# A change to a kernel

A Trainium2 kernel in raw Bass. Each change is traced through the code before it is run; then its result is given, and at the end why.

## The inputs

The reference program's inputs, by name, type and shape:

~~~text
L0_attn_hidden_states: float32 [4, 256, 256]
L0_attn_w_qkv: float32 [768, 256]
L0_attn_q_norm_w: float32 [256]
L0_attn_k_norm_w: float32 [256]
L0_attn_w_o: float32 [256, 256]
L0_ffn_w_up_q: int32 [1024, 256]
L0_ffn_w_up_scale: float32 [1024, 4]
L0_ffn_b_up: float32 [1024]
L0_ffn_w_up_lora_a: float32 [256, 16]
L0_ffn_w_up_lora_b: float32 [16, 1024]
L0_ffn_w_down_q: int32 [256, 1024]
L0_ffn_w_down_scale: float32 [256, 16]
L0_ffn_b_down: float32 [256]
L0_ffn_w_down_lora_a: float32 [1024, 16]
L0_ffn_w_down_lora_b: float32 [16, 256]
L1_attn_W_xproj: float32 [160, 256]
L1_attn_b_xproj: float32 [160]
L1_attn_W_dt: float32 [256, 128]
L1_attn_b_dt: float32 [256]
L1_attn_A_log: float32 [256, 16]
L1_ffn_ln1_w: float32 [256]
L1_ffn_ln2_w: float32 [256]
L1_ffn_Wq: float32 [256, 4096]
L1_ffn_Wk: float32 [256, 512]
L1_ffn_Wv: float32 [256, 512]
L1_ffn_Wo: float32 [4096, 256]
L1_ffn_Wr: float32 [256, 32]
L1_ffn_expert_bias: float32 [32]
L1_ffn_Wg: float32 [32, 256, 128]
L1_ffn_Wu: float32 [32, 256, 128]
L1_ffn_Wd: float32 [32, 128, 256]
L1_ffn_Wsg: float32 [256, 128]
L1_ffn_Wsu: float32 [256, 128]
L1_ffn_Wsd: float32 [128, 256]
~~~

## The kernel

This version passes the check below. Parts that the changes do not touch are left out, as marked.

~~~python
from contextlib import ExitStack
import numpy as np
import concourse.bass as bass
from concourse import mybir
F32 = mybir.dt.float32
F32R = mybir.dt.float32r
BF16 = mybir.dt.bfloat16
I32 = mybir.dt.int32
ALU = mybir.AluOpType
ACT = mybir.ActivationFunctionType
AX = mybir.AxisListType
ds = bass.ds
P = 128
B, S, D = 4, 256, 256
T = B * S
NT = T // P
KD = D // P
HALF = T // 2
TH = NT // 2
MASKED = -1e30
# ... lines 21 to 27 left out
NE, TOPK, FI = 32, 8, 128
class Count:
    def __init__(self, eng, sem):
        self.eng, self.sem, self.n = eng, sem, 0
    def add(self, ins):
        ins.then_inc(self.sem, 1)
        self.n += 1
    def settle(self):
        self.eng.wait_ge(self.sem, self.n)
def f(ap):
    return ap.bitcast(F32)
def product(pe, out, lhs, rhs, start=True, stop=True, shared=False):
    (lh, ll), (rh, rl) = lhs, rhs
    pe.matmul(out, ll, rh, start=start, stop=False, skip_group_check=shared)
    pe.matmul(out, lh, rl, start=False, stop=False, skip_group_check=shared)
    return pe.matmul(out, lh, rh, start=False, stop=stop, skip_group_check=shared)
class Norm:
    def __init__(self, core, tag, sb, eps, weight=None, twice=None, rms=False, plain=None, z=None):
        self.c, self.eps, self.weight, self.twice, self.rms, self.plain, self.z = core, eps, weight, twice, rms, plain, z
        sem = core.sem
        self.own = sem(f"{tag}_stats_written")
# ... lines 49 to 51 left out
        core.norm_vars, core.norms = core.norm_vars + rounds, core.norms + 1
# ... lines 53 to 59 left out
    def vector(self, dve, x, arrived=None, meanwhile=None):
        own = self.count = Count(dve, self.own)
        halves = [slice(h * TH, (h + 1) * TH) for h in range(2)]
        for h, ts in enumerate(halves):
# ... lines 64 to 67 left out
            for t in range(h * TH, (h + 1) * TH):
                dve.wait_ge(self.own, own.n - TH + 1)
# ... lines 70 to 110 left out
    def low(self, dve):
        for n, (half, k) in enumerate((h, k) for h in range(2) for k in range(KD)):
# ... lines 113 to 117 left out
            elif self.weight is not None:
                dve.scalar_tensor_tensor(self.c.xt_l[:, k, cols], bank, self.weight[:, k:k + 1],
                                         f(self.c.xt_h[:, k, cols]), ALU.mult, ALU.subtract).then_inc(self.lo_ready, 1)
            else:
                dve.tensor_tensor(self.c.xt_l[:, k, cols], bank, f(self.c.xt_h[:, k, cols]),
                                  ALU.subtract).then_inc(self.lo_ready, 1)
    def gpsimd(self, pool):
        for n in range(2 if self.twice is None else 4):
# ... lines 126 to 128 left out
            pool.tensor_tensor(to[:, ts], src[:, ts], self.c.neg_half[:, 0:TH], ALU.pow).then_inc(self.rstd_ready, 1)
# ... lines 130 to 137 left out
    def scalar(self, act):
        for n, (half, k) in enumerate((h, k) for h in range(2) for k in range(KD)):
            act.wait_ge(self.turned, 2 * self.norms_before + half + 1)
            cols = slice(half * HALF, half * HALF + HALF)
            scale = 1.0 if self.weight is None else self.weight[:, k:k + 1]
            act.activation(self.c.xt_h[:, k, cols], self.c.psum[:, 2 * half + k, :], ACT.Copy,
                           scale=scale).then_inc(self.hi_ready, 1)
    def ready(self, eng, half, k=KD - 1):
        eng.wait_ge(self.lo_ready, 2 * KD * self.norms_before + KD * half + k + 1)
class Core:
# ... lines 148 to 154 left out
        self.psum = ctx.enter_context(nc.psum_tensor("psum", [P, 8, 512], F32))
# ... lines 156 to 166 left out
    def xt(self, k, cols):
        return self.xt_h[:, k, cols], self.xt_l[:, k, cols]
def windowed_attention(core, x_in, w_qkv_t, q_norm_w, k_norm_w, w_o_t, consts, ffn):
    nc, sem, psum = core.nc, core.sem, core.psum
# ... lines 171 to 176 left out
    with scope:
        norm = Norm(core, "ln0", sb, 1e-5)
# ... lines 179 to 205 left out
        loaded_c = sem("a_constants_loaded")
# ... lines 207 to 291 left out
        def run(does):
            for kind, *what in schedule():
                if kind in does:
                    does[kind](*what)
# ... lines 296 to 311 left out
        with nc.Block() as block:
            @block.sync
            def _(sp):
                for t in range(NT):
                    sp.dma_start(core.x[:, t, :], x_in[t * P:(t + 1) * P, :]).then_inc(loaded_x[t // TH], 16)
                sp.dma_start(core.ident[:], consts["ident"]).then_inc(loaded_c, 16)
                sp.dma_start(cos_raw[:], consts["cos0"].rearrange("(t p) n -> p t n", p=P)).then_inc(loaded_c, 16)
                sp.dma_start(sin_raw[:], consts["sin0"].rearrange("(t p) n -> p t n", p=P)).then_inc(loaded_c, 16)
                for n, w in enumerate((q_norm_w, k_norm_w)):
                    sp.dma_start(norm_w[:, n, :], w.rearrange("(a n) -> a n", a=1).to_broadcast([P, D]))\
                        .then_inc(loaded_c, 16)
                sp.dma_start(mask[:], consts["window_mask"]).then_inc(loaded_c, 16)
                sp.dma_start(core.ident_bf[:], consts["ident_bf"]).then_inc(loaded_c, 16)
# ... lines 325 to 389 left out
            def _(pool):
# ... lines 391 to 393 left out
                pool.tensor_tensor(w_l[:], w_raw[:], f(w_h[:]), ALU.subtract).then_inc(w_ready, 1)
# ... lines 395 to 398 left out
                pool.tensor_tensor(wo_l[:], wo_raw[:], f(wo_h[:]), ALU.subtract).then_inc(w_ready, 1)
# ... lines 400 to 416 left out
            def _(dve):
                norm.vector(dve, core.x, [(loaded_x[h], 16 * TH) for h in range(2)])
                own = norm.count
                dve.wait_ge(loaded_c, 16 * 7)
# ... lines 421 to 432 left out
                def qkv(t):
# ... lines 434 to 444 left out
                    dve.tensor_scalar(msq[:, cols], sumsq[:, cols], 1.0 / D, 1e-6, ALU.mult, ALU.add).then_inc(msq_ready, 1)
                def split(t):
                    for n in range(2):
# ... lines 448 to 451 left out
                        dve.tensor_tensor(to, src, f(hi), ALU.subtract).then_inc(parts_lo, 1)
# ... lines 453 to 462 left out
                def peak(quad, u):
                    dve.wait_ge(scored, 3 * quad + u + 1)
                    n = 4 if u == 0 else 2
                    dve.tensor_reduce(neg_max[:, quad % 2, u, 0:n],
                                      psum[:, score_bank(quad, u), :].rearrange("p (h n) -> p h n", h=n),
                                      AX.X, ALU.max, negate=True).then_inc(max_ready, 1)
# ... lines 469 to 475 left out
                def normalise(g):
# ... lines 477 to 481 left out
                    dve.reciprocal(rden[:], bank[:, :, :, HD0]).then_inc(rden_ready, 1)
# ... lines 483 to 485 left out
                    dve.tensor_tensor(to, bank[:, :, :, 0:HD0], scale, ALU.mult).then_inc(attn_done, 1)
                def turn_o(b):
                    dve.wait_ge(o_hi, b + 1)
                    at = (slice(None), slice(None), slice(b * S, (b + 1) * S))
                    dve.tensor_tensor(core.xt_l[at], psum[:, proj_bank("turn_o", b), :].rearrange("p (k n) -> p k n", k=KD),
                                      f(core.xt_h[at]), ALU.subtract).then_inc(o_lo, 1)
# ... lines 492 to 499 left out
            def _(pe):
                pe.wait_ge(loaded_c, 16 * 7)
# ... lines 502 to 591 left out
class FfnWeights:
# ... lines 593 to 601 left out
    def load(self, sp):
        for (q_t, scale_t), q, s in zip(self.given, (self.up_q, self.down_q), (self.up_s, self.down_s)):
            sp.dma_start(q.bitcast(I32), q_t.rearrange("(k p) n -> p k n", p=P)).then_inc(self.loaded, 16)
            blocks = P // self.BLOCK
            for n in range(scale_t.shape[0]):
                k, h = n // blocks, n % blocks
                sp.dma_start(s[h * self.BLOCK:(h + 1) * self.BLOCK, k, :],
                             scale_t[n:n + 1, :].to_broadcast([self.BLOCK, s.shape[2]])).then_inc(self.loaded, 16)
    def dequantize(self, pool, n):
# ... lines 611 to 618 left out
        pool.tensor_tensor(scale[:, at], q[:, at], scale[:, at], ALU.mult).then_inc(self.scaled, 1)
def quantized_ffn(core, ffn, b_up, up_lora_a_t, up_lora_b, b_down, down_lora_a_t, down_lora_b):
    nc, sem, psum = core.nc, core.sem, core.psum
    UPC = FF // 512
    scope, sb = core.stage()
    with scope:
        norm = Norm(core, "ln1", sb, 1e-5)
# ... lines 626 to 648 left out
        UPB, DOWNB = (4, 5, 6, 7), (0, 1, 2, 3)
        with nc.Block() as block:
# ... lines 651 to 656 left out
            def _(act):
# ... lines 658 to 667 left out
                for n in range(2 * KF):
# ... lines 669 to 672 left out
                    act.activation(act_f[:, n % 4, :], psum[:, UPB[n % 4], :], ACT.Relu,
                                   bias=bias_up[:, m:m + 1]).then_inc(relu_done, 1)
            @block.gpsimd
            def _(pool):
                norm.gpsimd(pool)
                pool.wait_ge(w_hi, 1)
                pool.tensor_tensor(up_l[:], up_s, f(up_h[:]), ALU.subtract).then_inc(w_lo, 1)
                pool.wait_ge(w_hi, 2)
                pool.tensor_tensor(down_l[:], down_s, f(down_h[:]), ALU.subtract).then_inc(w_lo, 1)
                for n in range(2 * KF):
                    pool.wait_ge(a_hi, n + 1)
                    pool.tensor_tensor(act_l[:, n % KF, :], act_f[:, n % 4, :], f(act_h[:, n % KF, :]),
                                       ALU.subtract).then_inc(a_lo, 1)
# ... lines 686 to 711 left out
            def _(pe):
# ... lines 713 to 726 left out
                for c in range(2):
# ... lines 728 to 740 left out
                    for t in range(c * TH, (c + 1) * TH):
# ... lines 742 to 744 left out
                        for m in range(KF):
                            if t % TH == 0:
                                pe.wait_ge(a_lo, c * KF + m + 1)
                            ins = product(pe, psum[:, DOWNB[t % 4], 0:D], (act_h[:, m, cols], act_l[:, m, cols]),
                                          (down_h[:, m, :], down_l[:, m, :]), m == 0, m == KF - 1)
                        ins.then_inc(down_done, 1)
def selective_scan(core, w_xproj_t, b_xproj, w_dt_t, b_dt, a_log, b_rows, attention):
    nc, sem, psum = core.nc, core.sem, core.psum
# ... lines 753 to 757 left out
    with scope:
        norm_f = sb("xn_f", [P, KD, T], F32)
        norm = Norm(core, "ln2", sb, 1e-5, plain=norm_f)
# ... lines 761 to 781 left out
        scaled = sb("scaled", [P, 4, TH, P], F32)
# ... lines 783 to 813 left out
        def weighed(eng, i):
            by_vector = (i + 1) // SHARE
            if on_vector(i):
                eng.wait_ge(c_scaled_v, by_vector)
            else:
                eng.wait_ge(c_scaled, i + 1 - by_vector)
        with nc.Block() as block:
            @block.sync
            def _(sp):
                with nc.allow_non_contiguous_dma(reason="biases"):
                    for to, given in (
# ... lines 825 to 828 left out
                            (bias_c[:], b_xproj[DR + NS:].rearrange("(a n) -> a n", a=1).to_broadcast([P, NS])),
# ... lines 830 to 835 left out
                for n in range(NS):
                    if n >= BBUF:
                        sp.wait_ge(driven, KD * (n - BBUF + 1))
                    sp.dma_start(b_all[:, n % BBUF, :], b_rows[n:n + 1, :].to_broadcast([P, T]))\
# ... lines 840 to 842 left out
            def _(pool):
                norm.gpsimd(pool)
# ... lines 845 to 848 left out
                own.settle()
                own.add(pool.tensor_tensor(wx_l[:], wx_raw[:, :, 0:DR], f(wx_h[:]), ALU.subtract))
                pool.tensor_tensor(wdt_l[:], wdt_raw[:], f(wdt_h[:]), ALU.subtract).then_inc(w_ready, 1)
                for half in range(2):
                    for k in range(KD):
                        cols = slice(half * HALF, (half + 1) * HALF)
                        norm.ready(pool, half, k)
                        pool.tensor_tensor(core.xt_l[:, k, cols], norm_f[:, k, cols], f(core.xt_h[:, k, cols]),
                                           ALU.subtract).then_inc(split, 1)
                for c in range(2):
                    pool.wait_ge(r_hi, c + 1)
                    cols = slice(c * HALF, (c + 1) * HALF)
                    pool.tensor_tensor(dtr_l[:, cols], dtr_f[:, cols], f(dtr_h[:, cols]), ALU.subtract).then_inc(r_lo, 1)
                for at in range(STEPS):
# ... lines 863 to 868 left out
                    pool.tensor_tensor(drive[:, k, :], u[:, k, :], b_all[:, n % BBUF, :], ALU.mult).then_inc(driven, 1)
            @block.scalar
            def _(act):
                norm.scalar(act)
                act.wait_ge(loaded, 16 * 7)
                for c in range(2):
                    act.wait_ge(b_done, c + 1)
                    act.activation(b_f[:, c * HALF:(c + 1) * HALF], psum[0:NS, BB[c], :], ACT.Identity,
                                   bias=bias_b[:]).then_inc(b_out, 1)
                for c in range(2):
                    act.wait_ge(r_done, c + 1)
                    act.activation(dtr_f[:, c * HALF:(c + 1) * HALF], psum[:, RB[c], :], ACT.Identity,
                                   bias=bias_r[:]).then_inc(r_out, 1)
                for k in range(KD):
                    act.wait_ge(dt_done, k + 1)
                    z = psum[:, 2 * k:2 * k + 2, :]
                    act.activation(t1[:, k, :].rearrange("p (c n) -> p c n", c=2), z, ACT.Abs,
                                   bias=bias_dt[:, k:k + 1]).then_inc(soft, 1)
# ... lines 887 to 890 left out
                for k in range(KD):
                    act.wait_ge(soft, KD + k + 1)
                    act.activation(t2[:, k, :], t1[:, k, :], ACT.Ln, bias=1.0).then_inc(soft, 1)
# ... lines 894 to 905 left out
                def weigh(i):
# ... lines 907 to 910 left out
                    for t in range(TH):
                        ins = act.activation(scaled[:, i % 4, t, :], psum[:, TURNB + i % 2, t * P:(t + 1) * P], ACT.Copy,
                                             scale=c_cols[:, half * TH + t, n:n + 1])
# ... lines 914 to 922 left out
            def _(dve):
                norm.vector(dve, core.x)
                own = norm.count
                dve.wait_ge(c_done, 1)
                dve.tensor_tensor(c_cols[:], psum[:, CB, 0:NT * NS].rearrange("p (t n) -> p t n", t=NT),
                                  bias_c[:].rearrange("p (t n) -> p t n", t=1).to_broadcast([P, NT, NS]), ALU.add)\
                    .then_inc(c_ready, 1)
                for c in range(2):
                    cols = slice(c * HALF, (c + 1) * HALF)
# ... lines 932 to 934 left out
                dve.tensor_scalar(a_neg[:], a_neg[:], -1.0, None, ALU.mult).then_inc(a_ready, 1)
                dve.wait_ge(soft, 2 * KD)
                for k in range(KD):
                    own.add(dve.tensor_scalar(dt[:, k, :], t1[:, k, :], 1.0, 1.0, ALU.add, ALU.subtract))
                own.settle()
                own.add(dve.tensor_tensor(u[:], t1[:], dt[:], ALU.subtract))
                own.settle()
# ... lines 942 to 944 left out
                own.settle()
# ... lines 946 to 949 left out
                own.settle()
                for k in range(KD):
                    dve.wait_ge(soft, 2 * KD + k + 1)
                    own.add(dve.tensor_tensor(dt[:, k, :], t2[:, k, :], u[:, k, :], ALU.add))
                    own.settle()
                    dve.tensor_tensor(u[:, k, :], dt[:, k, :], norm_f[:, k, :], ALU.mult).then_inc(dt_ready, 1)
                def scan(i):
                    n, k, half = part(i)
                    cols = slice(half * HALF, (half + 1) * HALF)
# ... lines 959 to 962 left out
                    dve.tensor_tensor_scan(h[:, k, cols], psum[:, DECAYB + i % 2, :], drive[:, k, cols],
                                           0.0, ALU.mult, ALU.add).then_inc(scanned, 1)
                def weigh(i):
# ... lines 966 to 969 left out
                    dve.tensor_tensor(scaled[:, i % 4, :, :], psum[:, TURNB + i % 2, :].rearrange("p (t d) -> p t d", t=TH),
                                      c_cols[:, half * TH:(half + 1) * TH, n:n + 1].to_broadcast([P, TH, P]), ALU.mult)\
# ... lines 972 to 978 left out
                for k in range(KD):
                    dve.wait_ge(summed, PARTS - 2 * (KD - 1 - k))
                    for c in range(2):
                        x = core.x[:, c * TH:(c + 1) * TH, k * P:(k + 1) * P]
                        own.add(dve.tensor_tensor(x, psum[:, YB[k] + c, :].rearrange("p (t n) -> p t n", t=TH), x,
                                                  ALU.add))
                own.settle()
            @block.tensor
            def _(pe):
                norm.tensor(pe)
                pe.wait_ge(loaded, 16 * 7)
                for c in range(2):
                    norm.ready(pe, c)
# ... lines 992 to 1001 left out
                for c in range(2):
                    pe.wait_ge(split, KD * (c + 1))
                    cols = slice(c * HALF, (c + 1) * HALF)
                    for k in range(KD):
                        ins = product(pe, psum[:, RB[c], :], (wx_h[:, k, :], wx_l[:, k, :]), core.xt(k, cols),
# ... lines 1007 to 1010 left out
                for k in range(KD):
                    for c in range(2):
                        cols = slice(c * HALF, (c + 1) * HALF)
                        ins = product(pe, psum[:, DTB[2 * k + c], :], (wdt_h[:, k * P:(k + 1) * P], wdt_l[:, k * P:(k + 1) * P]),
                                      (dtr_h[:, cols], dtr_l[:, cols]))
                    ins.then_inc(dt_done, 1)
                def turn(i):
# ... lines 1018 to 1021 left out
                    for t in range(TH):
# ... lines 1023 to 1025 left out
                def add(i):
                    n, k, half = part(i)
                    weighed(pe, i)
                    pe.matmul(psum[:, YB[k] + half, :], core.ident[:], scaled[:, i % 4, :, :],
                              start=n == 0, stop=n == NS - 1, skip_group_check=True).then_inc(summed, 1)
# ... lines 1031 to 1049 left out
def causal_attention(core, z, ln1_w, weights_in, consts):
    nc, sem, psum = core.nc, core.sem, core.psum
# ... lines 1052 to 1054 left out
    with scope:
        ln_w = sb("ln1_w", [P, KD], F32)
        norm = Norm(core, "ln3", sb, 1e-5, weight=ln_w, twice=1e-5, z=z)
# ... lines 1058 to 1080 left out
        loaded_c = sem("d_constants_loaded")
# ... lines 1082 to 1116 left out
        def known(value, limit):
            return isinstance(value, int) and value < limit
# ... lines 1119 to 1124 left out
        def weight_piece(n):
            if n < 2 * KD:
                return wq_h, wq_l, wq_raw, n // 2, 1, slice(n % 2 * PIECE, (n % 2 + 1) * PIECE)
            if n == 2 * KD:
                return wkv_h, wkv_l, wkv_raw, 0, KD, slice(0, 2 * HD1)
            return wo_h, wo_l, wo_raw, 2 * (n - 2 * KD - 1), 2, slice(0, D)
# ... lines 1131 to 1164 left out
        def run(eng, does):
            def all_of(work):
                for kind, *what in work:
                    if kind in does:
                        does[kind](*what)
            all_of([*FIRST, *schedule(0, 0, 4, False)])
            with eng.Fori(0, KVH1 - 1) as g:
                all_of(schedule(g, 4, STEPS + 4, False))
            all_of(schedule(KVH1 - 1, 4, STEPS + 4, True))
        with nc.Block() as block:
            @block.sync
            def _(sp):
                with nc.allow_non_contiguous_dma(reason="a norm's weights"):
                    sp.dma_start(ln_w[:], ln1_w.rearrange("(k p) -> p k", p=P)).then_inc(loaded_c, 16)
                for n, name in enumerate(("cos1", "sin1")):
                    sp.dma_start(tables[:, 1, n, :, :], consts[name].rearrange("(t p) n -> p t n", p=P))\
                        .then_inc(loaded_c, 16)
                sp.dma_start(mask[:], consts["causal_mask"]).then_inc(loaded_c, 16)
# ... lines 1183 to 1186 left out
            def _(act):
# ... lines 1188 to 1195 left out
                act.wait_ge(loaded_c, 16 * 4)
                norm.scalar(act)
# ... lines 1198 to 1211 left out
                def softmax(g, s):
                    act.wait_ge(max_ready, STEPS * g + (s + 1))
                    for i, cols in enumerate((slice(0, P), slice(P, BANDS))):
                        act.activation(prob[:, s % 4, cols], psum[:, SCOREB[s % 2], cols], ACT.Exp,
                                       bias=neg_max[:, s % 2, i:i + 1],
# ... lines 1217 to 1224 left out
                run(act, dict(turn_q=turn_q, turn_k=turn_k, kv=kv, softmax=softmax, turn_probs=turn_probs, values=values,
                              weights=weights))
            @block.gpsimd
            def _(pool):
                def weights(g, piece):
# ... lines 1230 to 1233 left out
                    ins = pool.tensor_tensor(lo[:, where, cols], src, f(hi[:, where, cols]), ALU.subtract)
# ... lines 1235 to 1238 left out
                norm.gpsimd(pool)
# ... lines 1240 to 1248 left out
                def kv(g, b):
# ... lines 1250 to 1252 left out
                    cols = slice(0, 2 * HD1)
                    pool.tensor_tensor(kr[:].rearrange("p t n -> p (t n)"), part_a[:, slot, cols], part_b[:, slot, cols],
                                       ALU.add).then_inc(roped, 1)
                def softmax(g, s):
                    pool.wait_ge(rden_ready, STEPS * g + (s + 1))
                    for i, cols in enumerate((slice(0, P), slice(P, BANDS))):
                        at = prob[:, s % 4, cols]
                        ins = pool.tensor_tensor(at, at, rden[:, s % 4, i:i + 1].to_broadcast([P, (i + 1) * P]), ALU.mult)
                    ins.then_inc(p_normed, 1)
                run(pool, dict(q=q, kv=kv, softmax=softmax, weights=weights))
            @block.vector
            def _(dve):
                norm.vector(dve, core.x)
                dve.wait_ge(loaded_c, 16 * 4)
                dve.tensor_scalar(tables[:, 0], tables[:, 1], HD1 ** -0.5, None, ALU.mult).then_inc(tables_own, 1)
                dve.wait_ge(tables_own, 1)
                def rope(slot, src, kind, t, heads):
                    cos, sin = ((tables[:, kind, n, t:t + 1, :] if t is not None else tables[:, kind, n, :, :])
                                .to_broadcast([P, heads, HD1]) for n in range(2))
                    a, b = (x[:, slot, 0:heads * HD1].rearrange("p (h n) -> p h n", h=heads) for x in (part_a, part_b))
                    dve.tensor_tensor(a, src, cos, ALU.mult)
                    for c in range(2):
                        lo, hi = slice(c * HD1 // 2, (c + 1) * HD1 // 2), slice((1 - c) * HD1 // 2, (2 - c) * HD1 // 2)
                        ins = dve.tensor_tensor(b[:, :, lo], src[:, :, hi], sin[:, :, lo], ALU.mult)
# ... lines 1277 to 1284 left out
                def kv(g, b):
# ... lines 1286 to 1290 left out
                    dve.tensor_tensor(v_l[:, b % 2, :], bank[:, 0, HD1:], f(v_h[:, b % 2, :]), ALU.subtract)
                    rope(kv_index(0, b) % 2, bank[:, :, 0:HD1], 1, None, 2).then_inc(parts, 1)
                def turn_q(g, m, c):
# ... lines 1294 to 1296 left out
                    dve.tensor_tensor(q_l[:, m % 2, 2 * c:2 * c + 2, :], bank[:, :, 1, :], f(at),
                                      ALU.subtract).then_inc(qk_lo, 1)
                def turn_k(g, b):
                    dve.wait_ge(qk_hi, k_turn_index(g, b) + 1)
                    dve.tensor_tensor(k_l[:, b % 2, :], psum[:, TURNB, 0:S], f(k_h[:, b % 2, :]),
                                      ALU.subtract).then_inc(qk_lo, 1)
                def peak(g, s):
                    dve.wait_ge(scored, STEPS * g + (s + 1))
                    at = psum[:, SCOREB[s % 2], :].rearrange("p (c n) -> p c n", c=2)[:, :, 0:P]
                    dve.tensor_tensor(at, at, mask[:].rearrange("p (c n) -> p c n", c=1).to_broadcast([P, 2, P]),
                                      ALU.add).then_inc(masked, 1)
                    dve.wait_ge(masked, STEPS * g + (s + 1))
                    for i, cols in enumerate((slice(0, P), slice(P, BANDS))):
                        ins = dve.tensor_reduce(neg_max[:, s % 2, i:i + 1], psum[:, SCOREB[s % 2], cols], AX.X, ALU.max,
                                                negate=True)
                    ins.then_inc(max_ready, 1)
                def turn_probs(g, s):
                    dve.wait_ge(p_hi, STEPS * g + (s + 1))
                    dve.tensor_tensor(pt_l[:, s % 2, :], psum[:, PTURNB, 0:S], f(pt_h[:, s % 2, :]),
                                      ALU.subtract).then_inc(p_lo, 1)
                def softmax(g, s):
                    dve.wait_ge(exp_done, 2 * STEPS * g + (2 * s + 2 + 4))
                    dve.reciprocal(rden[:, s % 4, :], sums[:, s % 2, :]).then_inc(rden_ready, 1)
                def values(g, s):
                    dve.wait_ge(o_hi, STEPS * g + (s + 1))
                    dve.tensor_tensor(ot_l[:, s % 2, :], psum[:, PVB, 0:S], f(ot_h[:, s % 2, :]),
                                      ALU.subtract).then_inc(o_lo, 1)
# ... lines 1324 to 1332 left out
                run(dve, dict(q=q, kv=kv, turn_q=turn_q, turn_k=turn_k, peak=peak, turn_probs=turn_probs,
                              softmax=softmax, values=values, project_out=project_out))
            @block.tensor
            def _(pe):
                norm.tensor(pe)
                for half in range(2):
                    norm.ready(pe, half)
# ... lines 1340 to 1343 left out
                def q(g, m, i):
# ... lines 1345 to 1351 left out
                    for k in range(KD):
                        where = ds((g & 1) * KD + k, 1)
                        cols = slice((m % 2) * QC, (m % 2 + 1) * QC)
                        ins = product(pe, bank, core.xt(k, slice(b * S + i * P, b * S + (i + 1) * P)),
# ... lines 1356 to 1361 left out
                def kv(g, b):
# ... lines 1363 to 1366 left out
                    for i in range(2):
                        for k in range(KD):
                            where = ds((g & 1) * KD + k, 1)
                            ins = product(pe, psum[:, PROJB[0], i * 2 * HD1:(i + 1) * 2 * HD1],
                                          core.xt(k, slice(b * S + i * P, b * S + (i + 1) * P)),
# ... lines 1372 to 1391 left out
                def scores(g, s):
# ... lines 1393 to 1400 left out
                    ins = product(pe, second, (q_h[:, m % 2, h % QB, :], q_l[:, m % 2, h % QB, :]),
# ... lines 1402 to 1410 left out
                def values(g, s):
# ... lines 1412 to 1414 left out
                    product(pe, psum[:, PVB, 0:S], (v_h[:, b % 2, :], v_l[:, b % 2, :]),
# ... lines 1416 to 1418 left out
                def project_out(g, s):
# ... lines 1420 to 1426 left out
                    for i in range(2):
                        ins = product(pe, psum[:, WOB, i * D:(i + 1) * D],
# ... lines 1429 to 1432 left out
                run(pe, dict(q=q, kv=kv, turn_q=turn_q, turn_k=turn_k, scores=scores, turn_probs=turn_probs,
                             values=values, project_out=project_out))
def experts(core, z, ln2_w, w_router, bias, w_gate, w_up, w_down, shared_gate, shared_up, shared_down, out):
    nc, sem, psum = core.nc, core.sem, core.psum
    scope, sb = core.stage()
    SHARED = NE
    with scope:
        ln_w = sb("ln2_w", [P, KD], F32)
        norm = Norm(core, "ln4", sb, 1e-5, weight=ln_w, rms=True)
        wr_raw = sb("wr_raw", [P, KD, NE], F32)
        wr_h, wr_l = (sb(f"wr_{n}", [P, KD, NE], F32R) for n in "hl")
        bias_sb = sb("bias_sb", [P, NE], F32)
        score = sb("score", [P, NT, NE], F32)
        biased = sb("biased", [P, NT, NE], F32)
        top = sb("top", [P, NT, TOPK], F32)
        rest = sb("rest", [P, NT, NE], F32)
        total = sb("total", [P, NT], F32)
        weight = sb("weight", [P, NE + 1, NT], F32)
# ... lines 1451 to 1453 left out
        silu = sb("silu", [P, 2, HALF], F32)
        hid = sb("hid", [P, 2, HALF], F32)
        hid_h, hid_l = (sb(f"hid_{n}", [P, 2, T], F32R) for n in "hl")
        loaded_c = sem("e_constants_loaded")
        loaded = [sem(f"e_expert_loaded_{j}") for j in range(2)]
        wr_own = sem("e_router_high")
        wr_ready = sem("e_router_split")
        logits = sem("e_logits")
        sig = sem("e_scores")
        gu_hi = sem("e_gate_up_high")
        gu_ready = sem("e_gate_up_split")
        wd_hi = sem("e_down_high")
        wd_ready = sem("e_down_split")
        gu_done = sem("e_gate_up_done")
        silu_done = sem("e_silu_done")
        hid_ready = sem("e_hidden_ready")
        hid_hi = sem("e_hidden_high")
        hid_lo = sem("e_hidden_low")
# ... lines 1472 to 1480 stand in the diff
                    step(2 * i + j, j)
            step(SHARED, 0)
        with nc.Block() as block:
            @block.sync
# ... lines 1485 to 1492 stand in the diff
                        if not isinstance(e, int) or e < NE:
                            src = w.rearrange("e (k p) n -> p e k n", p=P)[:, ds(e, 1)]
                            sp.dma_start(raw[:, j, n:n + 1, :].rearrange("p a (k n) -> p a k n", k=KD), src)\
                                .then_inc(loaded[j], 16)
                        else:
                            sp.dma_start(raw[:, j, n, :].rearrange("p (k n) -> p k n", k=KD),
                                         src.rearrange("(k p) n -> p k n", p=P)).then_inc(loaded[j], 16)
                    src = w_down.rearrange("e p n -> p e n")[:, ds(e, 1)] if not isinstance(e, int) or e < NE else \
# ... lines 1501 to 1506 stand in the diff
                        sp.wait_ge(wd_ready, 2 * i + (j - 1))
                        load(2 * i + j, j)
                sp.wait_ge(wd_ready, SHARED - 1)
                load(SHARED, 0)
                for t in range(NT):
                    sp.wait_ge(added, NT * (NE + 1) + t + 1)
                    sp.dma_start(out[t * P:(t + 1) * P, :], core.x[:, t, :]).then_inc(stored, 16)
# ... lines 1514 to 1524 stand in the diff
                        act.wait_ge(gu_done, 2 * e - 2)
                    act.activation(gu_h[:, j], raw[:, j, 0:2, :].rearrange("p a (k n) -> p a k n", k=KD),
                                   ACT.Copy).then_inc(gu_hi, 1)
                def split_down(e, j):
                    if not isinstance(e, int) or e >= 2:
# ... lines 1530 to 1535 stand in the diff
                        split_gu(e + 1, 1 - j)
                    for c in range(2):
                        cols = slice(c * HALF, (c + 1) * HALF)
                        act.wait_ge(gu_done, 2 * e + (c + 1))
                        if not isinstance(e, int) or e > 0:
                            act.wait_ge(hid_ready, 2 * e + (c - 1))
# ... lines 1542 to 1555 stand in the diff
                    pool.tensor_tensor(gu_l[:, j], src, f(gu_h[:, j]), ALU.subtract).then_inc(gu_ready, 1)
                def split_down(e, j):
# ... lines 1558 to 1563 stand in the diff
                        split_gu(e + 1, 1 - j)
                    for c in range(2):
                        cols = slice(c * HALF, (c + 1) * HALF)
                        pool.wait_ge(hid_hi, 2 * e + (c + 1))
                        pool.tensor_tensor(hid_l[:, j, cols], hid[:, c, :], f(hid_h[:, j, cols]), ALU.subtract)\
                            .then_inc(hid_lo, 1)
                run(pool, step)
            @block.vector
            def _(dve):
                norm.vector(dve, z)
                own = norm.count
# ... lines 1575 to 1602 stand in the diff
                    src = psum[:, DOWNB + t // 2, (t % 2) * D:(t % 2 + 1) * D]
                    scale = weight[:, ds(e, 1), t] if not isinstance(e, int) else weight[:, e, t:t + 1]
                    dve.scalar_tensor_tensor(core.x[:, t, :], src, scale, core.x[:, t, :], ALU.mult, ALU.add)\
                        .then_inc(added, 1)
                def step(e, j):
                    for c in range(2):
                        dve.wait_ge(silu_done, 2 * e + (c + 1))
                        if not isinstance(e, int) or e > 0:
                            dve.wait_ge(hid_lo, 2 * e + (c - 1))
                        dve.tensor_tensor(hid[:, c, :], psum[:, UPB + c, :], silu[:, c, :], ALU.mult)\
                            .then_inc(hid_ready, 1)
# ... lines 1614 to 1633 stand in the diff
                    cols = slice(t * P, (t + 1) * P)
                    product(pe, psum[:, DOWNB + t // 2, (t % 2) * D:(t % 2 + 1) * D],
                            (hid_h[:, j, cols], hid_l[:, j, cols]), (wd_h[:, j, :], wd_l[:, j, :])).then_inc(down_done, 1)
                def down_half(e, c, j):
                    if c == 0:
                        pe.wait_ge(wd_ready, e + 1)
                    pe.wait_ge(hid_lo, 2 * e + (c + 1))
                    for t in range(c * TH, (c + 1) * TH):
                        down(e, t, j)
# ... lines 1643 to 1648 stand in the diff
                            for k in range(KD):
# ... lines 1650 to 1658 stand in the diff
        'L0_ffn_w_up_q', 'L0_ffn_w_up_scale', 'L0_ffn_b_up', 'L0_ffn_w_up_lora_a', 'L0_ffn_w_up_lora_b',
        'L0_ffn_w_down_q', 'L0_ffn_w_down_scale', 'L0_ffn_b_down', 'L0_ffn_w_down_lora_a', 'L0_ffn_w_down_lora_b',
        'L1_attn_W_xproj', 'L1_attn_b_xproj', 'L1_attn_W_dt', 'L1_attn_b_dt', 'L1_attn_A_log',
        'L1_ffn_ln1_w', 'L1_ffn_ln2_w', 'L1_ffn_Wq', 'L1_ffn_Wk', 'L1_ffn_Wv', 'L1_ffn_Wo', 'L1_ffn_Wr',
        'L1_ffn_expert_bias', 'L1_ffn_Wg', 'L1_ffn_Wu', 'L1_ffn_Wd', 'L1_ffn_Wsg', 'L1_ffn_Wsu', 'L1_ffn_Wsd']
_TURNED = ['L0_attn_w_qkv', 'L0_attn_w_o', 'L0_ffn_w_up_q', 'L0_ffn_w_up_scale', 'L0_ffn_w_up_lora_a',
           'L0_ffn_w_down_q', 'L0_ffn_w_down_scale', 'L0_ffn_w_down_lora_a', 'L1_attn_W_xproj', 'L1_attn_W_dt']
def program(nc, a, consts, out):
    with ExitStack() as ctx:
        core = Core(nc, ctx)
# ... lines 1669 to 1682 left out
def _constants():
# ... lines 1684 to 1690 left out
    causal = np.where(i[None, :] <= i[:, None], 0.0, MASKED)
    beyond = np.where(i[None, :] > i[:, None], 0.0, MASKED)
# ... lines 1693 to 1727 left out
~~~

## The check

Each version is built for the chip and then run in the instruction-level simulator with its race detector on. The run must end, and the outputs must be finite and agree with the reference within bounds. A version can fail by a data race, a semaphore race, a deadlock, NaN or inf, wrong values, a read of memory that it has not written, or a refusal by the build. The simulator fills memory that was never written with NaN and refuses most reads of bytes that still belong to an earlier tile. The race detector takes semaphore waits and drains, with what follows from them, as order. Queue order serves between TensorE's matmuls and transposes, except in the row-tile case below; on another engine it does not order a compute instruction's write after an earlier compute instruction's read, whatever the distance. It also counts as data races, when nothing orders them, two engines on one PSUM bank and 32-partition quadrant, reads included; two matmuls from different row tiles of one tiling mode into one bank and quadrant; and two Pool instructions in which different Q7 cores both read or both write the same 16 partitions, the cores being counted from each operand's start partition. A wait on an engine's compute instruction covers its earlier compute instructions. Most reads of SBUF or PSUM bytes last written under another tensor's name are refused, padding included.

## Change 1, to the kernel above

~~~diff
--- before.py
+++ after.py
@@ -1472,9 +1472,11 @@
         down_done = sem("e_down_done")
         added = sem("e_added")
         stored = sem("e_stored")
-        GATEB, UPB, DOWNB = 0, 2, 4
-        def run(eng, step):
+        GATEB, UPB, DOWNB, LOGITB = 0, 2, 4, 7
+        def run(eng, step, route=None):
             step(0, 0)
+            if route is not None:
+                route()
             step(1, 1)
             with eng.Fori(1, NE // 2) as i:
                 for j in range(2):
@@ -1485,8 +1487,6 @@
             def _(sp):
                 with nc.allow_non_contiguous_dma(reason="a norm's weights"):
                     sp.dma_start(ln_w[:], ln2_w.rearrange("(k p) -> p k", p=P)).then_inc(loaded_c, 16)
-                sp.dma_start(wr_raw[:], w_router.rearrange("(k p) n -> p k n", p=P)).then_inc(loaded_c, 16)
-                sp.dma_start(bias_sb[:], bias.rearrange("(a n) -> a n", a=1).to_broadcast([P, NE])).then_inc(loaded_c, 16)
                 def load(e, j):
                     for n, w in enumerate((w_gate, w_up)):
                         src = shared_gate if n == 0 else shared_up
@@ -1501,6 +1501,8 @@
                         shared_down.rearrange("p (a n) -> p a n", a=1)
                     sp.dma_start(raw[:, j, 2:3, :], src).then_inc(loaded[j], 16)
                 load(0, 0)
+                sp.dma_start(wr_raw[:], w_router.rearrange("(k p) n -> p k n", p=P)).then_inc(loaded_c, 16)
+                sp.dma_start(bias_sb[:], bias.rearrange("(a n) -> a n", a=1).to_broadcast([P, NE])).then_inc(loaded_c, 16)
                 load(1, 1)
                 with sp.Fori(1, NE // 2) as i:
                     for j in range(2):
@@ -1514,11 +1516,6 @@
                 sp.wait_ge(stored, 16 * NT)
             @block.scalar
             def _(act):
-                act.wait_ge(loaded_c, 16 * 3)
-                norm.scalar(act)
-                act.wait_ge(logits, 1)
-                act.activation(score[:], psum[:, 4, 0:NT * NE].rearrange("p (t e) -> p t e", t=NT),
-                               ACT.Sigmoid).then_inc(sig, 1)
                 def split_gu(e, j):
                     act.wait_ge(loaded[j], 24 * e + (48 - 24 * j))
                     if not isinstance(e, int) or e >= 2:
@@ -1530,6 +1527,12 @@
                         act.wait_ge(down_done, NT * e - NT)
                     act.activation(wd_h[:, j], raw[:, j, 2, :], ACT.Copy).then_inc(wd_hi, 1)
                 split_gu(0, 0)
+                act.wait_ge(loaded_c, 16 * 3)
+                norm.scalar(act)
+                def route():
+                    act.wait_ge(logits, 1)
+                    act.activation(score[:], psum[:, LOGITB, 0:NT * NE].rearrange("p (t e) -> p t e", t=NT),
+                                   ACT.Sigmoid).then_inc(sig, 1)
                 def step(e, j):
                     split_down(e, j)
                     if not isinstance(e, int) or e < SHARED:
@@ -1542,14 +1545,10 @@
                         act.activation(silu[:, c, :], psum[:, GATEB + c, :], ACT.Silu).then_inc(silu_done, 1)
                         act.wait_ge(hid_ready, 2 * e + (c + 1))
                         act.activation(hid_h[:, j, cols], hid[:, c, :], ACT.Copy).then_inc(hid_hi, 1)
-                run(act, step)
+                run(act, step, route)
             @block.gpsimd
             def _(pool):
                 norm.gpsimd(pool)
-                pool.wait_ge(loaded_c, 16 * 3)
-                pool.tensor_copy(wr_h[:], wr_raw[:]).then_inc(wr_own, 1)
-                pool.wait_ge(wr_own, 1)
-                pool.tensor_tensor(wr_l[:], wr_raw[:], f(wr_h[:]), ALU.subtract).then_inc(wr_ready, 1)
                 def split_gu(e, j):
                     src = raw[:, j, 0:2, :].rearrange("p a (k n) -> p a k n", k=KD)
                     pool.wait_ge(gu_hi, e + 1)
@@ -1558,6 +1557,10 @@
                     pool.wait_ge(wd_hi, e + 1)
                     pool.tensor_tensor(wd_l[:, j], raw[:, j, 2, :], f(wd_h[:, j]), ALU.subtract).then_inc(wd_ready, 1)
                 split_gu(0, 0)
+                pool.wait_ge(loaded_c, 16 * 3)
+                pool.tensor_copy(wr_h[:], wr_raw[:]).then_inc(wr_own, 1)
+                pool.wait_ge(wr_own, 1)
+                pool.tensor_tensor(wr_l[:], wr_raw[:], f(wr_h[:]), ALU.subtract).then_inc(wr_ready, 1)
                 def step(e, j):
                     split_down(e, j)
                     if not isinstance(e, int) or e < SHARED:
@@ -1575,28 +1578,6 @@
                 for t in range(NT):
                     dve.tensor_tensor(core.x[:, t, :], core.x[:, t, :], z[:, t, :], ALU.add).then_inc(added, 1)
                 own.add(dve.memset(weight[:, NE, :], 1.0))
-                dve.wait_ge(loaded_c, 16 * 3)
-                dve.wait_ge(sig, 1)
-                own.add(dve.tensor_tensor(biased[:], score[:],
-                                          bias_sb[:].rearrange("p (t e) -> p t e", t=1).to_broadcast([P, NT, NE]), ALU.add))
-                own.settle()
-                for t in range(NT):
-                    own.add(dve.max(top[:, t, :], biased[:, t, :]))
-                own.settle()
-                for t in range(NT):
-                    own.add(dve.match_replace(rest[:, t, :], top[:, t, :], biased[:, t, :], MASKED))
-                own.settle()
-                own.add(dve.tensor_tensor(biased[:], biased[:], rest[:], ALU.not_equal))
-                own.settle()
-                own.add(dve.tensor_tensor(score[:], score[:], biased[:], ALU.mult))
-                own.settle()
-                own.add(dve.tensor_reduce(total[:], score[:], AX.X, ALU.add))
-                own.settle()
-                own.add(dve.reciprocal(total[:], total[:]))
-                own.settle()
-                own.add(dve.tensor_tensor(weight[:, 0:NE, :], score[:].rearrange("p t e -> p e t"),
-                                          total[:].rearrange("p (e t) -> p e t", e=1).to_broadcast([P, NE, NT]), ALU.mult))
-                own.settle()
                 def add(e, t):
                     dve.wait_ge(down_done, NT * e + ((t | 1) + 1))
                     dve.wait_ge(added, NT * e + (t + 1))
@@ -1614,20 +1595,42 @@
                         if not isinstance(e, int) or e > 0:
                             for t in range(c * TH, (c + 1) * TH):
                                 add(e - 1, t)
-                run(dve, step)
+                def route():
+                    dve.wait_ge(loaded_c, 16 * 3)
+                    dve.wait_ge(sig, 1)
+                    own.add(dve.tensor_tensor(biased[:], score[:],
+                                              bias_sb[:].rearrange("p (t e) -> p t e", t=1).to_broadcast([P, NT, NE]), ALU.add))
+                    own.settle()
+                    for t in range(NT):
+                        own.add(dve.max(top[:, t, :], biased[:, t, :]))
+                    own.settle()
+                    for t in range(NT):
+                        own.add(dve.match_replace(rest[:, t, :], top[:, t, :], biased[:, t, :], MASKED))
+                    own.settle()
+                    own.add(dve.tensor_tensor(biased[:], biased[:], rest[:], ALU.not_equal))
+                    own.settle()
+                    own.add(dve.tensor_tensor(score[:], score[:], biased[:], ALU.mult))
+                    own.settle()
+                    own.add(dve.tensor_reduce(total[:], score[:], AX.X, ALU.add))
+                    own.settle()
+                    own.add(dve.reciprocal(total[:], total[:]))
+                    own.settle()
+                    own.add(dve.tensor_tensor(weight[:, 0:NE, :], score[:].rearrange("p t e -> p e t"),
+                                              total[:].rearrange("p (e t) -> p e t", e=1).to_broadcast([P, NE, NT]), ALU.mult))
+                    own.settle()
+                run(dve, step, route)
                 for t in range(NT):
                     add(SHARED, t)
             @block.tensor
             def _(pe):
                 norm.tensor(pe)
-                pe.wait_ge(wr_ready, 1)
-                for t in range(NT):
-                    norm.ready(pe, t // TH)
-                    for k in range(KD):
-                        ins = product(pe, psum[:, 4, t * NE:(t + 1) * NE], core.xt(k, slice(t * P, (t + 1) * P)),
-                                      (wr_h[:, k, :], wr_l[:, k, :]), k == 0, k == KD - 1)
-                ins.then_inc(logits, 1)
-                pe.wait_ge(sig, 1)
+                def route():
+                    pe.wait_ge(wr_ready, 1)
+                    for t in range(NT):
+                        for k in range(KD):
+                            ins = product(pe, psum[:, LOGITB, t * NE:(t + 1) * NE], core.xt(k, slice(t * P, (t + 1) * P)),
+                                          (wr_h[:, k, :], wr_l[:, k, :]), k == 0, k == KD - 1)
+                    ins.then_inc(logits, 1)
                 def down(e, t, j):
                     if t % 2 == 0:
                         pe.wait_ge(added, NT * e + (t + 2))
@@ -1643,6 +1646,8 @@
                 def step(e, j):
                     pe.wait_ge(gu_ready, e + 1)
                     for c in range(2):
+                        if isinstance(e, int) and e == 0:
+                            norm.ready(pe, c)
                         if not isinstance(e, int) or e > 0:
                             pe.wait_ge(hid_ready, 2 * e + (c - 1))
                         for n, bank in enumerate((GATEB + c, UPB + c)):
@@ -1650,9 +1655,11 @@
                                 ins = product(pe, psum[:, bank, :], (gu_h[:, j, n, k, :], gu_l[:, j, n, k, :]),
                                               core.xt(k, slice(c * HALF, (c + 1) * HALF)), k == 0, k == KD - 1)
                         ins.then_inc(gu_done, 1)
+                        if isinstance(e, int) and e == 1:
+                            pe.wait_ge(sig, 1)
                         if not isinstance(e, int) or e > 0:
                             down_half(e - 1, c, 1 - j)
-                run(pe, step)
+                run(pe, step, route)
                 for c in range(2):
                     down_half(SHARED, c, 0)
 _INS = ['L0_attn_hidden_states', 'L0_attn_w_qkv', 'L0_attn_q_norm_w', 'L0_attn_k_norm_w', 'L0_attn_w_o',
~~~

### Trace

**Step 1. The diff by hunk.**
- Constants: `LOGITB = 7` is added beside `GATEB, UPB, DOWNB = 0, 2, 4`; `run` takes `route` and calls it between `step(0, 0)` and `step(1, 1)`.
- sync: the DMAs of `wr_raw` and `bias_sb` (semaphore `loaded_c`) move after `load(0, 0)`.
- scalar: `split_gu(0, 0)` now precedes `norm.scalar(act)`; the Sigmoid becomes `route` and reads bank 7 instead of bank 4.
- gpsimd: the `wr_h`/`wr_l` split moves after `split_gu(0, 0)`.
- vector: the top-k block becomes `route`, issued after step 0.
- tensor: the router products become `route`, writing bank 7; their `norm.ready(pe, t // TH)` calls go.
- tensor step: `norm.ready(pe, c)` is added for e = 0; `pe.wait_ge(sig, 1)` moves into step 1, before `down_half(0, c, 0)`.

**Step 2. DMA counts.** `loaded_c` still receives 16 for each of `ln_w`, `wr_raw`, `bias_sb`, 48 in all. Both remaining waiters ask for `16 * 3`, the full total, so no partial count is used. `split_gu(0, 0)` on scalar asks `loaded[0]` for 24*0 + 48 = 48, which is the three DMAs of `load(0, 0)` at 16 each. On the queue, `load(0, 0)` precedes the constants and has no visible need of `norm.scalar`. Scalar therefore gets through both waits.

**Step 3. Can the new order stop?** Scalar: split 0, norm, step 0, route, step 1. Pool: norm, split 0, router split, step 0. Vector: norm, residual adds, step 0, route, step 1. Tensor: norm, step 0, route, step 1. Tensor step 0 needs `gu_ready` >= 1 (pool after scalar's first split) and lo_ready from vector. Tensor then posts `gu_done` 1 and 2, scalar posts silu, vector posts `hid_ready`, scalar posts `hid_hi` and pool posts `hid_lo`. Tensor's route needs `wr_ready`, posted before pool's step 0. It posts `logits`, scalar's route posts `sig`, and vector's route follows. Tensor's step 1 waits for `sig` only after its own route. No cycle appears among the printed lines.

**Step 4. Bank 7.** Logits occupy `t * NE` to `(t + 1) * NE`, with NT * NE = 8 * 32 = 256 fp32 columns, or 1 KiB of the 2 KiB bank. `DOWNB + t // 2` gives banks 4, 4, 5, 5, 6, 6, 7, 7 for t = 0..7, so down products for t = 6, 7 reuse bank 7. Does a down product run against the Sigmoid's read? The first down product lies in step 1, after `pe.wait_ge(sig, 1)`, and `sig` is posted by that Sigmoid. The reuse of bank 7 is ordered. Each logits group completes before the next starts, so `first_mm` clearing the bank's bits harms no open group.

**Step 5. Router weights on vector.** `add(0, t)` is reached in step 1, and `weight[:, 0:NE, :]` is written in route and settled before that. `weight[:, NE, :]` is memset earlier, counted in `own`, and covered by a later `own.settle()`. Every read of `bias_sb` and `score` follows `loaded_c` and `sig`. The router's `wr_h`, `wr_l` are written by pool and covered by `wr_ready`. These moved reads all have a writer ahead of them.

**Step 6. What the removed waits protected in banks 0 to 3.** Before the change, the router loop called `norm.ready(pe, 0)` for t = 0..3 and `norm.ready(pe, 1)` for t = 4..7, then waited for `sig`. Hence both halves of the norm had been evacuated before any gate or up product.

The norm's banks follow from `scalar`: `psum[:, 2 * half + k, :]`. Half 0 uses bank 0 (k = 0) and bank 1 (k = 1); half 1 uses bank 2 (k = 0) and bank 3 (k = 1). `low` on vector runs through the same (half, k) order, taking its `bank` operand and subtracting `xt_h` to make `xt_l`, each posting `lo_ready`.

**Step 7. Tensor step 0 by hand.** After `gu_ready` >= 1, c = 0 calls `norm.ready(pe, 0)`. With k = KD - 1 = 1 the wait is `lo_ready` >= base + 2*0 + 1 + 1 = base + 2. That covers n = 0 and n = 1 of `low`, which is half 0 only.

No `hid_ready` wait applies at e = 0. The loop then takes `(GATEB + c, UPB + c)` = (0, 2). Bank 0 was half 0, k = 0, and is released. Bank 2 is half 1, k = 0. Its scalar read is scalar's n = 2, and its low-part read on vector is n = 2, which posts base + 3. Neither is within base + 2.

**Step 8. Does another line order bank 2's readers?** `gu_ready` >= 1 comes from pool's split of expert 0, after `gu_hi` >= 1. Scalar now posts that `gu_hi` in `split_gu(0, 0)`, ahead of `norm.scalar(act)`, so it says nothing of the norm's activations. Pool's `norm.gpsimd` computes rstd, an input of the transposes, and so does not show their evacuation. `lo_ready` at base + 2 comes from vector's n = 1 and carries at most vector's own compute up to that instruction and what vector had waited for by then. Scalar's n = 2 activation follows its n = 1 on a queue and is not implied. The inside of `norm.tensor` is left out; it produces `turned`, which half 1's activation must wait for, and the separate `ready` exists for the evacuation.

So the up product into bank 2, columns 0 to 511, all four quadrants, is unordered against scalar's Copy into `xt_h[:, 0, 512:1024]` and vector's `scalar_tensor_tensor` into `xt_l` of the same columns. This is a write after read on the same bytes and also two engines on one bank and quadrant. The Trainium skill's PSUM page states that TensorE writing against a ScalarE or VectorE read of one bank × quadrant raises a collision rather than being arbitrated.

**Step 9. The other banks of step 0.** c = 1 calls `norm.ready(pe, 1)`, waiting for base + 4, then writes banks 1 and 3: both are free. Step 1, c = 0 waits `hid_ready` >= 1 before banks 0 and 2, and c = 1 waits for 2 before 1 and 3. In the `Fori`, at e = 2 the waits are 3 and 4; at e = 32 they are 63 and 64. The pattern holds, and only the c = 0 write of bank 2 at e = 0 is exposed. The router's route reads both halves of xt after step 0's base + 4 wait, so dropping its own ready calls costs nothing.

**Step 10. Weighing.** Deadlock, unwritten reads and bank 7 close. The fault that remains is the half-0 release before a write that also takes bank 2, a half-1 bank. Its missing order does not depend on the schedule, so the race detector should report it; corrupted `xt` would be a later consequence. The forecast is a data race on PSUM bank 2 at expert 0's first up product.

Verdict before the run: it fails with a data race (chance of passing: 4 in 100).

### Result

The version failed with a data race.

~~~text
PsumBankConflict: PSUM bank conflict (core 0): PE WRITE(psum) and the earlier Activation READ(psum) both use PSUM bank 2, partitions 0-31, and nothing orders them: the earlier instruction is Activation instruction #1399 and engine PE is only synchronized with Activation instructions through #1398.
Prior Instruction I-9999 : ACT Activation wait:S[norm_half_turned]>=10 out=[dt.float32r@xt_h_set+512:[[2048, 128], [1, 512]]] in=[dt.float32@psum_set+1024:[[4096, 128], [1, 512]], 0, dt.float32@ln2_w_set:[[2, 128], [1, 1]], 0] func=ActivationFunctionType.Copy  update:S[norm_high_ready]++1
Current Instruction I-10604 :  PE Matmult out=[dt.float32@psum_set+1024:[[4096, 128], [1, 512]]] in=[dt.float32r@xt_h_set:[[2048, 128], [1, 512]], dt.float32r@gu_l_set+256:[[1024, 128], [1, 128]]] start_tensor_calc=True stop_tensor_calc=False tile_size=(128, 128) tile_position=(0, 0) 
~~~

## Trying a fix

Step 7 found this: Activation #1399 reads `psum_set+1024`, bank 2, while PE is ordered only through #1398 before its up product into those columns. The repair can wait for half 1's bank before each product; `norm.ready(pe, 1, c)` asks exactly that, keeping the new order.

~~~diff
--- before.py
+++ after.py
@@ -1648,5 +1648,5 @@
                     for c in range(2):
                         if isinstance(e, int) and e == 0:
-                            norm.ready(pe, c)
+                            norm.ready(pe, 1, c)
                         if not isinstance(e, int) or e > 0:
                             pe.wait_ge(hid_ready, 2 * e + (c - 1))
~~~

At c = 0 the wait becomes base + 3, which covers both halves of half 0 and vector's n = 2; that subtraction needs scalar's `xt_h`, so bank 2 is released by both readers. At c = 1 it stays base + 4. The norm depends on nothing in step 0, so no new deadlock arises. What remains is a second fault hidden behind the first, perhaps around bank 7 or the moved router; steps 3 to 5 make that unlikely. Chance of passing: 88 in 100.

The patched version passed the check.

The run confirms that a `lo_ready` count of base + 3 before expert 0's first products closes the conflict; the patched version was not run on a chip. The patch cures the fault. It orders a little more than the fault needs: the gate products into bank 0 wait for half 1, k = 0 too, though only the up products need it. "both halves of half 0" is false: n = 0 and 1 are its two k blocks. That `low` waits for scalar's `xt_h` rests on left-out lines.

## Why change 1 failed

The check's rule decides it: two engines on one PSUM bank and quadrant need an order. Before the change, `norm.ready(pe, t // TH)` for both halves and `pe.wait_ge(sig, 1)` stood before every expert product. The Trainium skill's PSUM page says hardware does not arbitrate such accesses, and here the write may also overwrite data that the norm has not yet read, so a run on a chip could give wrong values too (not run).

The trace in hindsight. The forecast of the trace was right; steps 7 and 8 decided it. Step 2 is false in "Both remaining waiters": three engines wait for `16 * 3`, namely scalar, pool and vector's `route`; each still asks the full 48. It is also false in "precedes the constants" for `ln_w`, which is still issued before `load(0, 0)`; nothing turns on it. Step 9 is false in "In the `Fori`" for e = 32: `Fori(1, NE // 2)` ends at e = 31, with waits 61 and 62, and e = 32 is `step(SHARED, 0)`, where 63 and 64 hold. Step 8 rested partly on left-out lines, those of `low` and `norm.tensor`; for scalar's read the message settles that doubt with "only synchronized with Activation instructions through #1398".

To carry over. When a wait for a whole stage is split into waits per half, list the PSUM banks that each half's consumer writes and compare them with the banks that this half's wait releases, since a split by index may pair the banks differently on the two sides.
